# Boundary-score products and sums reworked from four-column chunks to one column at a time, with a double-buffered q load, products kept in xt, and x loaded again for the residual

A Trainium2 kernel in raw Bass, reviewed for correctness before it was run.

## The reference

~~~python
import numpy as np
import jax
import jax.numpy as jnp
def _softmax(x, axis=-1):
    return jax.nn.softmax(x, axis=axis)
def _gelu(x):
    return jax.nn.gelu(x, approximate=True)
def _silu(x):
    return jax.nn.silu(x)
def _sigmoid(x):
    return jax.nn.sigmoid(x)
def _layernorm(x, axis=-1, eps=1e-05):
    m = jnp.mean(x, axis=axis, keepdims=True)
    v = jnp.var(x, axis=axis, keepdims=True)
    return (x - m) / jnp.sqrt(v + eps)
def _scatter_add(tgt, idx, src, axis=0):
    return tgt.at[idx].add(src)
def _segment_sum(src, seg, n):
    return jax.ops.segment_sum(src, seg, n)
kernel_name = 'mk_metaformer_d1_conv_nchw256_r2_3c3033'
def setup_inputs(seed: int=0):
    np.random.seed(seed)
    _w = jnp.asarray
    def _rec_inputs():
        import jax
        import jax.numpy as jnp
        _gk = jax.random.key(seed)
        x = 1.167e-05 + 1 * jax.random.normal(jax.random.fold_in(_gk, 1), (1, 128, 40, 40), jnp.float32)
        return x
    x = _rec_inputs()
    def _L0_conv_setup():
        import jax, jax.numpy as jnp
        import numpy as np
        DIM = 128
        HEADS = 8
        SIZE = 40
        K = 17
        PAD = K // 2
        K2 = K * K
        def _unfold(img, k):
            B, C = (img.shape[0], img.shape[1])
            p = jax.lax.conv_general_dilated_patches(img, (k, k), (1, 1), 'VALID')
            return p.reshape(B, C * k * k, -1)
        key = jax.random.key(seed)
        ks = jax.random.split(key, 4)
        x = jax.random.normal(ks[0], (1, DIM, SIZE, SIZE), dtype=jnp.float32)
        w_qkv = jax.random.normal(ks[1], (3 * DIM, DIM), dtype=jnp.float32) * 0.05
        b_qkv = jnp.zeros((3 * DIM,), dtype=jnp.float32)
        w_proj = jax.random.normal(ks[2], (DIM, DIM), dtype=jnp.float32) * 0.05
        b_proj = jnp.zeros((DIM,), dtype=jnp.float32)
        return {'x': x, 'w_qkv': w_qkv, 'b_qkv': b_qkv, 'w_proj': w_proj, 'b_proj': b_proj}
    _L0_conv_all = _L0_conv_setup()
    _L0_conv_in = {k: v for k, v in _L0_conv_all.items() if k in ('w_qkv', 'b_qkv', 'w_proj', 'b_proj')}
    del _L0_conv_all
    def _L0_ffn_setup():
        import jax, jax.numpy as jnp
        import numpy as np
        NUM_EXPERTS = 8
        TOP_K = 2
        B, S, D = (8, 4096, 128)
        def _moe(tokens, router_w, w1, b1, w2, b2):
            N = tokens.shape[0]
            E = router_w.shape[0]
            logits = tokens.astype(jnp.float32) @ router_w.astype(jnp.float32).T
            probs = jax.nn.softmax(logits, axis=-1)
            rw, re = jax.lax.top_k(probs, TOP_K)
            if TOP_K > 1:
                rw = rw / jnp.maximum(rw.sum(-1, keepdims=True), 1e-12)
            rw = rw.astype(tokens.dtype)
            combine = jnp.zeros((N, E), tokens.dtype).at[jnp.arange(N)[:, None], re].set(rw)
            out = tokens
            for e in range(E):
                h = jax.nn.gelu(tokens @ w1[e] + b1[e], approximate=False)
                y = h @ w2[e] + b2[e]
                out = out + combine[:, e:e + 1] * y
            return out
        key = jax.random.key(seed)
        ks = jax.random.split(key, 4)
        scale = 1.0 / np.sqrt(D).astype(np.float32)
        return {'input_embeddings': jax.random.normal(ks[0], (B, S, D), jnp.float32), 'router_w': jax.random.normal(ks[1], (NUM_EXPERTS, D), jnp.float32) * scale, 'w1': jax.random.normal(ks[2], (NUM_EXPERTS, D, D), jnp.float32) * scale, 'b1': jnp.zeros((NUM_EXPERTS, D), jnp.float32), 'w2': jax.random.normal(ks[3], (NUM_EXPERTS, D, D), jnp.float32) * scale, 'b2': jnp.zeros((NUM_EXPERTS, D), jnp.float32)}
    _L0_ffn_all = _L0_ffn_setup()
    _L0_ffn_in = {k: v for k, v in _L0_ffn_all.items() if k in ('router_w', 'w1', 'b1', 'w2', 'b2')}
    del _L0_ffn_all
    return {'x': x, 'L0_conv_w_qkv': _L0_conv_in['w_qkv'], 'L0_conv_b_qkv': _L0_conv_in['b_qkv'], 'L0_conv_w_proj': _L0_conv_in['w_proj'], 'L0_conv_b_proj': _L0_conv_in['b_proj'], 'L0_ffn_router_w': _L0_ffn_in['router_w'], 'L0_ffn_w1': _L0_ffn_in['w1'], 'L0_ffn_b1': _L0_ffn_in['b1'], 'L0_ffn_w2': _L0_ffn_in['w2'], 'L0_ffn_b2': _L0_ffn_in['b2']}
def reference(x, L0_conv_w_qkv, L0_conv_b_qkv, L0_conv_w_proj, L0_conv_b_proj, L0_ffn_router_w, L0_ffn_w1, L0_ffn_b1, L0_ffn_w2, L0_ffn_b2):
    import jax
    import jax.numpy as jnp
    def _L0_conv_ref(x, w_qkv, b_qkv, w_proj, b_proj):
        import jax, jax.numpy as jnp
        import numpy as np
        DIM = 128
        HEADS = 8
        SIZE = 40
        K = 17
        PAD = K // 2
        K2 = K * K
        def _unfold(img, k):
            B, C = (img.shape[0], img.shape[1])
            p = jax.lax.conv_general_dilated_patches(img, (k, k), (1, 1), 'VALID')
            return p.reshape(B, C * k * k, -1)
        B, C, H, W = x.shape
        L = H * W
        c1 = C // HEADS
        scale = c1 ** (-0.5)
        m = jnp.ones((1, 1, H, W), dtype=x.dtype)
        m = jnp.pad(m, ((0, 0), (0, 0), (PAD, PAD), (PAD, PAD)))
        mask_w = _unfold(m, K).transpose(0, 2, 1)
        xt = x.reshape(B, C, L).transpose(0, 2, 1)
        qkv = xt @ w_qkv.T + b_qkv
        q, k, v = jnp.split(qkv, 3, axis=2)
        q = (q * scale).reshape(B, L, HEADS, c1).transpose(0, 2, 1, 3)
        def windows(t):
            img = t.transpose(0, 2, 1).reshape(B, C, H, W)
            img = jnp.pad(img, ((0, 0), (0, 0), (PAD, PAD), (PAD, PAD)))
            flat = _unfold(img, K)
            tw = flat.reshape(B, K2, C, L).transpose(0, 3, 1, 2)
            tw = tw.reshape(B, L, K2, HEADS, c1).transpose(0, 3, 1, 2, 4)
            return tw
        k_w = windows(k)
        v_w = windows(v)
        attn = jnp.einsum('bhnc,bhnlc->bhnl', q, k_w)
        attn = jax.nn.softmax(attn, axis=-1)
        attn = attn * mask_w[:, None]
        out = jnp.einsum('bhnl,bhnlc->bhnc', attn, v_w)
        out = out.transpose(0, 2, 1, 3).reshape(B, L, C)
        out = out @ w_proj.T + b_proj
        out = out.reshape(B, W, H, C).transpose(0, 3, 1, 2)
        return out
    def _L0_ffn_ref(input_embeddings, router_w, w1, b1, w2, b2):
        import jax, jax.numpy as jnp
        import numpy as np
        NUM_EXPERTS = 8
        TOP_K = 2
        B, S, D = (8, 4096, 128)
        def _moe(tokens, router_w, w1, b1, w2, b2):
            N = tokens.shape[0]
            E = router_w.shape[0]
            logits = tokens.astype(jnp.float32) @ router_w.astype(jnp.float32).T
            probs = jax.nn.softmax(logits, axis=-1)
            rw, re = jax.lax.top_k(probs, TOP_K)
            if TOP_K > 1:
                rw = rw / jnp.maximum(rw.sum(-1, keepdims=True), 1e-12)
            rw = rw.astype(tokens.dtype)
            combine = jnp.zeros((N, E), tokens.dtype).at[jnp.arange(N)[:, None], re].set(rw)
            out = tokens
            for e in range(E):
                h = jax.nn.gelu(tokens @ w1[e] + b1[e], approximate=False)
                y = h @ w2[e] + b2[e]
                out = out + combine[:, e:e + 1] * y
            return out
        b, s, d = input_embeddings.shape
        tokens = input_embeddings.reshape(b * s, d)
        return _moe(tokens, router_w, w1, b1, w2, b2).reshape(b, s, d)
    def _gn(v, G=32, eps=1e-05):
        B_, C_, H_, W_ = v.shape
        g = v.reshape(B_, G, C_ // G, H_, W_)
        m = jnp.mean(g, axis=(2, 3, 4), keepdims=True)
        s = jnp.var(g, axis=(2, 3, 4), keepdims=True)
        return ((g - m) / jnp.sqrt(s + eps)).reshape(v.shape)
    def _ln_c(v, eps=1e-06):
        m = jnp.mean(v, axis=1, keepdims=True)
        s = jnp.var(v, axis=1, keepdims=True)
        return (v - m) / jnp.sqrt(s + eps)
    def _ln_t(v, eps=1e-05):
        m = jnp.mean(v, axis=-1, keepdims=True)
        s = jnp.var(v, axis=-1, keepdims=True)
        return (v - m) / jnp.sqrt(s + eps)
    def _to_tokens(v):
        B_, C_, H_, W_ = v.shape
        return v.reshape(B_, C_, H_ * W_).transpose(0, 2, 1)
    def _from_tokens(t, like):
        B_, C_, H_, W_ = like.shape
        return t.transpose(0, 2, 1).reshape(B_, C_, H_, W_)
    x = x + _L0_conv_ref(_ln_c(x), L0_conv_w_qkv, L0_conv_b_qkv, L0_conv_w_proj, L0_conv_b_proj)
    t = _to_tokens(x)
    t = t + _L0_ffn_ref(_ln_t(t), L0_ffn_router_w, L0_ffn_w1, L0_ffn_b1, L0_ffn_w2, L0_ffn_b2)
    x = _from_tokens(t, x)
    return x
_drawn_inputs = setup_inputs
def setup_inputs(seed=0):
    import zlib
    import numpy as np
    out = dict(_drawn_inputs(seed))
    spreads = {'L0_conv_b_qkv': (0.0, 0.8),
     'L0_conv_b_proj': (0.0, 0.1),
     'L0_ffn_b1': (0.0, 0.326),
     'L0_ffn_b2': (0.0, 0.1)}
    factors = {}
    for name, (base, spread) in spreads.items():
        noise = np.random.default_rng([zlib.crc32(name.encode()), seed]).standard_normal(out[name].shape)
        drawn = base * np.exp(spread * noise) if base else spread * noise
        out[name] = jnp.asarray(drawn.astype(out[name].dtype))
    for name, factor in factors.items():
        out[name] = (out[name] * factor).astype(out[name].dtype)
    return out
~~~

## The kernel before

This version passed the check below.

Parts that the change does not touch are left out, as marked.

~~~python
from contextlib import ExitStack
import numpy as np
import concourse.bass as bass
from concourse import mybir
F32 = mybir.dt.float32
I32 = mybir.dt.int32
ALU = mybir.AluOpType
ACT = mybir.ActivationFunctionType
AX = mybir.AxisListType.X
C = 128
HEADS = 8
HC = C // HEADS
SZ = 40
L = SZ * SZ
K = 17
PAD = K // 2
K2 = K * K
PS = SZ + 2 * PAD
IMG = 3168
IMGP = PS + IMG
SLAB = (PS + 1) * K
NU = 9
FRONT, REAR = C - 1 - K, C - 1
GAP = REAR + FRONT
ZBUF = GAP + C * SLAB
NZK, NZV = 4, 4
SKEW = 1079
BIG = 1e30
Q = 400
NQ = L // Q
NB = 3
NC3 = 3 * C + K
KTW = NU * C + K
GW = 26
YP = SZ + 2 * 8 - 1
NCC = HC - 1
KH = SZ + 8
BOFF = 80
BW = 208
HB = C // 2
TKW = 216
NSPLIT = 4
KIMX = PS * (PS + 1)
NX = SZ + NCC - 1
GX = NX * (PS + 1)
GX0 = 21
XC = 4
NXC = SZ // XC
XE = XC * SZ
GROUPS = ((0, 4), (4, 8), (8, 12), (12, 15))
GIMG = (SZ - 1) * PS + SZ + NCC
TW = 32
NTW = C // TW
TS = TW // HC
NPS = TS + 1
PW, PL = 34, 8
PN = PL + PW * SZ + 4
NR = 23
E8 = 8
TT = 100
NT = L // TT
# ... lines 62 to 112 left out
CAT, CTAB = consts()
# ... lines 114 to 134 left out
def program(nc, x_in, wq_t, wqr_t, wk_t, wv_t, wp_t, bq_rot, bq_n, bkv, bproj, rw_t, w1, b1_t, w2, b2, ctab, out):
    with ExitStack() as ctx:
        def sb(name, cols, dt=F32):
            return ctx.enter_context(nc.sbuf_tensor(name, [C, cols], dt))
        def sem(name):
            return ctx.enter_context(nc.semaphore(name))
        def dram(name, n):
            return nc.dram_tensor(name, [n], F32, kind="Internal")
        def v(t, off, *dims, parts=C, p0=0):
            pitch = t[:].ap[0][0]
            return bass.AP(t[:].tensor, t[:].offset + p0 * pitch + off, [[pitch, parts]] + [list(d) for d in dims])
        def dv(t, off, *dims):
            return bass.AP(t[:].tensor, off, [list(d) for d in dims])
        con = sb("con", CTAB.shape[1])
        def cv(name, *dims, off=0, parts=C):
            o, n = CAT[name]
            return v(con, o + off, *(dims or [(1, n)]), parts=parts)
        kimg, vimg = sb("kimg", IMGP), sb("vimg", IMGP)
        xt, xln = sb("xt", L), sb("xln", NCC * XE)
        qrot, sbd, ebd = sb("qrot", SZ * YP), sb("sbd", SZ * YP), sb("ebd", L)
        wide = sb("wide", L + NX * SZ)
        frot = wide[:, 0:L]
        tok = frot
        lg = wide[:, L:2 * L]
        dkx = wide[:, L:L + NX * SZ]
        qn = frot
        qb = xln
        qy = ebd
        den, rt = sb("den", SZ * NB), sb("rt", SZ * NB)
        uv = [sb(f"uv{i}", SLAB) for i in range(2)]
        skb = sb("skb", 2 * NU * C)
        sk = [skb[:, i * NU * C:(i + 1) * NU * C] for i in range(2)]
        zt = sb("zt", 3 * NU * C)
        slabs = sb("slabs", 2 * NU * C + 2 * KTW + 4 * 8 * KH + 2 * 8 * KH)
        kt = [slabs[:, i * KTW:(i + 1) * KTW] for i in range(2)]
        a0 = 2 * KTW
        sv = [slabs[:, a0 + i * NU * C:a0 + (i + 1) * NU * C] for i in range(2)]
        a0 += 2 * NU * C
        inj, wsplit, wb = [[slabs[:, a0 + (2 * j + i) * 8 * KH:a0 + (2 * j + i + 1) * 8 * KH] for i in range(2)]
                           for j in range(3)]
        scn, exb = sb("scn", 2 * NB * NC3), sb("exb", 2 * NB * NC3)
        ex = [exb[:, i * NB * NC3:(i + 1) * NB * NC3] for i in range(2)]
        lowest = sb("lowest", 2 * NB)
        pm = [sb(f"pm{i}", PN) for i in range(2)]
        mx = [sb(f"mx{i}", 6 * SZ) for i in range(2)]
        pb = sb("pb", 2 * SZ)
        osel = sb("osel", NPS * SZ)
        prb = sb("prb", 2 * L)
        pr = [prb[:, i * L:(i + 1) * L] for i in range(2)]
        kh = [prb[:, i * KTW:(i + 1) * KTW] for i in range(2)]
        kx = prb[:, 0:KIMX]
        kprod, kacc = sb("kprod", NCC * XE), sb("kacc", 2 * XE)
        gk = [[v(scn, i * GX0 * (PS + 1), (1, GX0 * (PS + 1))) for i in range(2)],
              [v(sv[0], i * (GX - GX0 * (PS + 1)), (1, GX - GX0 * (PS + 1))) for i in range(2)]]
        wq2, wqr, wk, wv, wp = sb("wq2", 2 * C), sb("wqr", C), sb("wk", C), sb("wv", C), sb("wp", C)
        gv, gv_own = zt, skb
        qhalf = kimg
        rexp = zt
        bqr, bqn, bk2, bp = sb("bqr", SZ), sb("bqn", 1), sb("bk2", 2), sb("bp", 1)
        rw, b1s, b2s = sb("rw", E8), sb("b1s", E8), sb("b2s", C)
        w1s, w2s = sk
        mean_w = sb("mean_w", C)
        epst = sb("epst", 2)
        stat = sb("stat", 2 * NT)
        hb = [v((kimg, vimg)[e // 4], e % 4 * Q, (1, Q)) for e in range(E8)]
        hw = [v(scn, i * Q, (1, Q)) for i in range(2)]
        combt = sbd
        ps = ctx.enter_context(nc.psum_tensor("ps", [C, 8 * 512], F32))
        def bank(b, *dims, off=0, parts=C, p0=0):
            return v(ps, 512 * b + off, *dims, parts=parts, p0=p0)
        kimd, vimd = dram("kimd", (C + 2 * HC + 1) * KIMX), dram("vimd", (C + 2 * HC) * IMGP)
        qd = dram("qd", C * L)
        zsl = dram("zsl", (NZK + NZV) * ZBUF + GAP)
        frd = dram("frd", 2 * C * L)
        combd = dram("combd", E8 * L)
        names = """x_in w_q w_kv w_late consts const_set zero_img zero_buf gaps_in
            mean_ready centred sq_ready var_ready std_ready rstd_ready rstd_spread normed
            k_ready v_ready k_copied v_copied qn_ready qn_copied qn_out
            bq_scaled qy_ready qy_copied qr_ready qr_copied
            kx_zero kx_copied kx_out vim_out vim_in dk_ready gv_ready qb_zero kmul kadd_part kadd_sum kadd
            zslab zt_ready zt_copied
            qhalf_in slab_copied w_ready inj_ready kt_half kt_turned scores_done shifted exps pt_done mask_ready masked
            kh_zero kh_copied pb_masked eb_red av_done o_used fd_ready
            eb_perm vprod vacc rot_out nat_in zsum rden rexp_ready r_nat att_nat proj_done
            resid logit_ready route comb_ready comb_t comb_copied
            h_ready comb_out c_ready gelu_done weighted y_done y_evac y_sum out_sent""".split()
        S = {n: sem(n) for n in names}
        zstored = [sem(f"zstored{i}") for i in range(2)]
        zskewed = [sem(f"zskewed{i}") for i in range(2)]
        stored = [sem(f"stored{i}") for i in range(2)]
        skewv = [sem(f"skewv{i}") for i in range(2)]
        gk_in = [sem(f"gk_in{i}") for i in range(2)]
        q_in = [sem(f"q_in{i}") for i in range(len(GROUPS))]
        weights_in = [sem(f"weights_in{k}") for k in range(1, NQ)]
        block = ctx.enter_context(nc.Block())
        ZORDER = (0, 1, 2, 3)
        RROWS = ((0, 16, 0), (9, 32, 16), (25, 40, 39))
        ROT = []
        for y in range(SZ):
            if not ROT or K * y // C != K * ROT[-1][0] // C:
                ROT.append([y, y])
            ROT[-1][1] = y + 1
        def zt_bank(n, g):
# ... lines 238 to 240 left out
        def store_slab(eng, b, src, done):
            eng.dma_start(dv(zsl, zrow(b), (SLAB, C), (1, SLAB)), src[:]).then_inc(done, 16)
        def load_skewed(eng, b, dst, off, done):
            eng.dma_start(v(dst, off, (1, SKEW)),
                          dv(zsl, zrow(b) - FRONT, (SLAB + 1, C), (1, SKEW))).then_inc(done, 16)
        def images_out(eng, img, d, done):
            eng.dma_start(dv(d, 0, (IMGP, C), (1, IMGP)), img[:]).then_inc(done, 16)
            eng.dma_start(dv(d, C * IMGP, (IMGP, 2 * HC), (1, IMGP)), v(img, 0, (1, IMGP), parts=2 * HC)).then_inc(done, 16)
        def images_in(eng, d, before, own, done):
            n = 8 * NCC
# ... lines 251 to 253 left out
            eng.dma_start(v(own, 0, (1, GIMG), parts=n),
                          dv(d, K + 1 - HC, (IMGP + 1, NCC), (HC * IMGP, 8), (1, GIMG))).then_inc(done, 16)
        def edges_in(eng, part):
            a, n = ((0, GX0), (GX0, NX - GX0))[part]
            for dst, row in zip(gk[part], (2 * HC + 1, 0)):
                eng.dma_start(v(dst, 0, (1, n * (PS + 1)), parts=8 * NCC),
                              dv(kimd, row * KIMX + (K + 1 - HC + a) * (PS + 1), (KIMX + PS + 1, NCC), (HC * KIMX, 8),
                                 (1, n * (PS + 1)))).then_inc(gk_in[part], 16)
        def live(cc):
            return 8 * (NCC - cc)
        def weight_slab(j, e):
# ... lines 265 to 282 left out
        NROUTE = 26
        @block.sync
        def _(sp):
            sp.wait_ge(S["const_set"], 4)
            for k in range(NQ):
                sp.dma_start(xt[:, k * Q:(k + 1) * Q], x_in[:, k * Q:(k + 1) * Q]).then_inc(S["x_in"], 16)
            sp.dma_start(wk[:], wk_t).then_inc(S["w_kv"], 16)
            sp.dma_start(wv[:], wv_t).then_inc(S["w_kv"], 16)
# ... lines 291 to 297 left out
            n = NZK + NZV + 1
            sp.dma_start(dv(zsl, 0, (ZBUF, n), (1, GAP)), v(pm[0], 0, (1, GAP), parts=n)).then_inc(S["gaps_in"], 16)
            def zk_store(n):
                sp.wait_ge(S["zslab"], n + 1)
                store_slab(sp, ZORDER[n], uv[n & 1], zstored[n & 1])
            def zk_load(n):
                sp.wait_ge(zstored[n & 1], 16 * (n // 2 + 1))
                if n >= 2:
                    sp.wait_ge(S["zt_ready"], 3 * (n - 1))
                load_skewed(sp, ZORDER[n], sk[n & 1], K * ZORDER[n], zskewed[n & 1])
            def q_load(c, g):
                if c == 0:
                    sp.wait_ge(S["qb_zero"], 1)
                    sp.wait_ge(S["qn_out"], 16)
                else:
                    sp.wait_ge(S["kmul"], 4 * (c - 1) + g + 1)
                for cc in range(*GROUPS[g]):
                    n = NCC - cc
                    sp.dma_start(v(qb, cc * XE, (1, XE), parts=8 * n),
                                 dv(qd, cc * L + c * XE, (0, n), (HC * L, 8), (1, XE))).then_inc(q_in[g], 16)
            zk_store(0)
            sp.wait_ge(S["kx_copied"], 1)
            sp.dma_start(dv(kimd, 0, (KIMX, C), (1, KIMX)), kx).then_inc(S["kx_out"], 16)
            sp.dma_start(dv(kimd, C * KIMX, (KIMX, 2 * HC + 1), (1, KIMX)), v(kx, 0, (1, KIMX), parts=2 * HC + 1)
                         ).then_inc(S["kx_out"], 16)
            sp.wait_ge(S["zero_buf"], 4)
            sp.wait_ge(S["gaps_in"], 16)
            zk_load(0)
            sp.wait_ge(S["qn_copied"], NQ)
            sp.dma_start(dv(qd, 0, (L, C), (1, L)), qn).then_inc(S["qn_out"], 16)
            zk_store(1)
            sp.wait_ge(S["kx_out"], 32)
            edges_in(sp, 0)
            zk_load(1)
# ... lines 332 to 348 left out
            def load(x):
                sp.wait_ge(stored[x & 1], 16 * (x // 2 + 1))
                if x < 2:
                    sp.wait_ge(S["dk_ready"], 2)
                else:
                    sp.wait_ge(S["av_done"], x - 1)
                load_skewed(sp, NZK + x % NZV, sv[x & 1], 0, skewv[x & 1])
            store(0)
            store(1)
            load(0)
            load(1)
            for g in range(len(GROUPS)):
                q_load(1, g)
            sp.wait_ge(S["v_copied"], NQ)
            images_out(sp, vimg, vimd, S["vim_out"])
            for i in range(SZ):
                if i + 2 < SZ:
                    store(i + 2)
                if i == 0:
                    q_load(2, 0)
                c, g = divmod(i + 9, XC)
                if c < NXC:
                    q_load(c, g)
                if 2 <= i:
                    load(i)
                if i == SZ - 3:
                    sp.wait_ge(S["kt_turned"], 36)
                    sp.wait_ge(S["vim_out"], 32)
                    sp.wait_ge(S["zt_ready"], 3 * NZK)
                    images_in(sp, vimd, gv, gv_own, S["vim_in"])
            sp.wait_ge(S["gv_ready"], 1)
            sp.dma_start(v(w1s, 0, (C, E8), (1, C)), w1.rearrange("e d f -> d e f")).then_inc(S["w_late"], 16)
            sp.dma_start(v(w2s, 0, (C, E8), (1, C)), w2.rearrange("e d f -> d e f")).then_inc(S["w_late"], 16)
            sp.wait_ge(S["fd_ready"], SZ)
            for i in range(2):
                sp.dma_start(dv(frd, i * C * L, (L, C), (1, L)), frot[:]).then_inc(S["rot_out"], 16)
            sp.wait_ge(S["rot_out"], 32)
            sp.wait_ge(S["inj_ready"], SZ)
            for y0, y1 in ROT:
                r0 = K * y0 % C
                sp.dma_start(v(sbd, y0 * SZ, (SZ, y1 - y0), (1, SZ)),
                             dv(frd, r0 * L + y0 * SZ, (L, C), (K * L + SZ, y1 - y0), (1, SZ))
                             ).then_inc(S["nat_in"], 16)
            sp.wait_ge(S["comb_copied"], NQ)
            sp.dma_start(dv(combd, 0, (L, E8), (1, L)), v(combt, 0, (1, L), parts=E8)).then_inc(S["comb_out"], 16)
            sp.wait_ge(S["comb_out"], 16)
            for k in range(1, NQ - 1):
                sp.dma_start(v(slabs, (k - 1) * Q, (2 * Q, E8), (1, Q)),
                             dv(combd, k * Q, (0, C), (L, E8), (1, Q))).then_inc(weights_in[k - 1], 16)
            for i in range(2):
                sp.dma_start(v((qrot, ebd)[i], 0, (Q, 4), (1, Q)),
                             dv(combd, 4 * i * L + (NQ - 1) * Q, (0, C), (L, 4), (1, Q))).then_inc(weights_in[NQ - 2], 16)
            for k in range(NQ):
                sp.wait_ge(S["y_sum"], k + 1)
                sp.dma_start(out[:, k * Q:(k + 1) * Q], xln[:, k * Q:(k + 1) * Q]).then_inc(S["out_sent"], 16)
            sp.wait_ge(S["out_sent"], 16 * NQ)
        @block.gpsimd
        def _(pool):
            gp = nc.gpsimd
            gp.memset(pm[0][:], 0.0).then_inc(S["zero_buf"], 1)
            gp.memset(kimg[:], 0.0).then_inc(S["zero_img"], 1)
            gp.memset(vimg[:], 0.0).then_inc(S["zero_img"], 1)
            pool.wait_ge(S["x_in"], 16 * NQ)
            pool.dma_start(con[:], ctab).then_inc(S["consts"], 16)
            gp.memset(pm[1][:], 0.0).then_inc(S["zero_buf"], 1)
            for i in range(2):
                gp.memset(sk[i][:], 0.0).then_inc(S["zero_buf"], 1)
            for i in range(2):
                gp.memset(v(sv[i], SKEW, (1, NU * C - SKEW)), 0.0).then_inc(S["zero_buf"], 1)
                gp.memset(v(kt[i], NU * C, (1, K)), 0.0).then_inc(S["zero_buf"], 1)
            gp.memset(qrot[:], 0.0).then_inc(S["zero_buf"], 1)
            gp.memset(sbd[:], 0.0).then_inc(S["zero_buf"], 1)
            pool.wait_ge(S["var_ready"], 1)
            gp.memset(kx, 0.0).then_inc(S["kx_zero"], 1)
            pool.wait_ge(S["qy_ready"], NQ)
            gp.memset(qb[:], 0.0).then_inc(S["qb_zero"], 1)
            def spread(x):
                if x >= 2:
                    pool.wait_ge(S["scores_done"], NB * (x - 1))
                for dst, d0, a, n, b in bands(x):
                    gp.tensor_tensor(v((wb, wsplit)[dst][x & 1], TW * (a - d0), (2 * TW, n), (8, 4), (1, 8)),
                                     cv("band", (8, n), (K, 4), (1, 8), off=BOFF - 7 + x + 4 * a - HB * b),
                                     v((qrot, qhalf)[(a + b) & 1], x * YP + 4 * a, (8, n), (1, 4), (1, 8)), ALU.mult
                                     ).then_inc(S["w_ready"], 1)
            def boundary(x):
                pool.wait_ge(S["kadd"], x // XC + 1)
                gp.tensor_tensor(v(inj[x & 1], 0, (8, KH), (1, 8)), cv("hot_of", (0, KH), (1, 8)),
                                 v(sbd, x * YP, (1, KH), (1, 8)), ALU.mult).then_inc(S["inj_ready"], 1)
            def mask(x):
                if x >= 2:
                    pool.wait_ge(S["masked"], x - 1)
                gp.tensor_tensor(v(mx[x & 1], 0, (SZ, 6), (1, SZ)), cv("rm", (SZ, 6), (1, SZ)),
                                 cv("cm", (SZ, 6), (0, SZ), off=x), ALU.mult).then_inc(S["mask_ready"], 1)
            def boundary_mul(c, g):
                a, z = GROUPS[g]
                pool.wait_ge(q_in[g], 16 * (z - a) * (c + 1))
                if g < 3:
                    pool.wait_ge(S["kadd_sum"], 4 * (c - 1) + max(g, 1))
                else:
                    pool.wait_ge(S["kadd"], c)
                n = 8 * NCC
                gp.tensor_tensor(v(kprod, a * XE, (XE, z - a), (1, XE), parts=n), v(qb, a * XE, (XE, z - a), (1, XE), parts=n),
                                 v(dkx, (c * XC + a) * SZ, (SZ, z - a), (1, XE), parts=n), ALU.mult).then_inc(S["kmul"], 1)
            pool.wait_ge(S["consts"], 16)
            pool.wait_ge(S["qr_copied"], NQ)
            mask(0)
            mask(1)
            pool.wait_ge(S["qhalf_in"], 32)
            spread(0)
            spread(1)
            pool.wait_ge(S["dk_ready"], 2)
            boundary(0)
            boundary(1)
            boundary_mul(1, 0)
            boundary_mul(1, 1)
            for i in range(SZ + 2):
                if 2 <= i + 1 < SZ:
                    spread(i + 1)
                    boundary(i + 1)
                if 2 <= i < SZ:
                    mask(i)
                c, g = divmod(i + 6, XC)
                if (c, g) > (1, 1) and c < NXC:
                    boundary_mul(c, g)
                if i == SZ - 1:
                    pool.wait_ge(S["vim_in"], 32)
                    gp.tensor_tensor(v(gv, 0, (1, GIMG), parts=8 * NCC), v(gv, 0, (1, GIMG), parts=8 * NCC),
                                     v(gv_own, 0, (1, GIMG), parts=8 * NCC), ALU.subtract).then_inc(S["gv_ready"], 1)
            for k in range(NQ):
                pool.wait_ge(S["y_evac"], k + 1)
                gp.tensor_tensor(xln[:, k * Q:(k + 1) * Q], xln[:, k * Q:(k + 1) * Q],
                                 tok[:, k * Q:(k + 1) * Q], ALU.add).then_inc(S["y_sum"], 1)
        def norm_scalar(act, n0, src, dst, eps):
            for k in range(NQ):
# ... lines 483 to 489 left out
        def _(act):
# ... lines 491 to 539 left out
            def half_blocks(x):
                if x == 0:
                    act.wait_ge(S["zt_copied"], 3)
                    act.wait_ge(S["kx_out"], 32)
                else:
                    act.wait_ge(S["kt_turned"], x)
# ... lines 546 to 588 left out
            with act.Fori(1, NQ) as k:
                for e in range(E8):
                    gelu(k, e, 1)
        def norm_tensor(pe, n0, src, waits, between=lambda: None):
            for k in range(NQ):
                for s_, n in waits(k):
# ... lines 595 to 613 left out
        def _(pe):
# ... lines 615 to 617 left out
            for k in range(NQ):
                pe.wait_ge(S["normed"], k + 1)
                mm(bank(k, (1, Q)), wk[:], xln[:, k * Q:(k + 1) * Q], start=True, stop=True).then_inc(S["k_ready"], 1)
            pe.wait_ge(S["w_q"], 80)
            for k in range(NQ):
                mm(bank(4 + k, (1, Q)), wqr[:], xln[:, k * Q:(k + 1) * Q], start=True, stop=True).then_inc(S["qn_ready"], 1)
            for k in range(NQ):
                pe.wait_ge(S["k_copied"], k + 1)
                mm(bank(k, (1, Q)), wv[:], xln[:, k * Q:(k + 1) * Q], start=True, stop=True).then_inc(S["v_ready"], 1)
            for k in range(NQ):
                pe.wait_ge(S["qn_copied"], k + 1)
# ... lines 629 to 733 left out
            for cc in range(NCC):
                n = live(cc)
                for k in range(NQ):
                    pe.wait_ge(S["vprod"], NQ * cc + k + 1)
                    last = mm(bank(4 + k, (1, Q)), cv("sel", (1, C), off=HC - 1 - cc, parts=n),
                              v(pr[cc & 1], k * Q, (1, Q), parts=n), start=(cc == 0), stop=(cc == NCC - 1),
                              skip_group_check=True)
                last.then_inc(S["vacc"], 1)
            pe.wait_ge(S["vprod"], NQ * NCC)
            pe.wait_ge(S["rexp_ready"], NB)
            for k in range(NQ):
# ... lines 745 to 825 left out
        def normalise(dve, n0, k, cen, dst):
            c = slice(k * Q, (k + 1) * Q)
            dve.wait_ge(S["rstd_spread"], n0 + k + 1)
            nc.vector.tensor_tensor(dst[:, c], cen[:, c], bank(4 + k, (1, Q)), ALU.mult).then_inc(S["normed"], 1)
        def norm_vector(dve, n0, src, cen, dst, chunks):
            for k in range(NQ):
                c = slice(k * Q, (k + 1) * Q)
                dve.wait_ge(S["mean_ready"], n0 + k + 1)
                nc.vector.tensor_tensor(cen[:, c], src[:, c], bank(k, (1, Q)), ALU.subtract).then_inc(S["centred"], 1)
            dve.wait_ge(S["std_ready"], n0 // NQ + 1)
            nc.vector.reciprocal(v(stat, NT, (1, NT), parts=TT), v(stat, 0, (1, NT), parts=TT)).then_inc(S["rstd_ready"], 1)
            for k in range(chunks):
                normalise(dve, n0, k, cen, dst)
        @block.vector
        def _(dve):
            tt = nc.vector.tensor_tensor
            nc.vector.memset(mean_w[:], 1.0 / C).then_inc(S["const_set"], 1)
            nc.vector.memset(epst[:, 0:1], 1e-6).then_inc(S["const_set"], 1)
            nc.vector.memset(epst[:, 1:2], 1e-5).then_inc(S["const_set"], 1)
            nc.vector.memset(b2s[:], 0.0).then_inc(S["const_set"], 1)
            dve.wait_ge(S["x_in"], 16 * NQ)
            norm_vector(dve, 0, xt, tok, xln, NQ)
            dve.wait_ge(S["w_q"], 80)
            nc.vector.tensor_scalar(bqr[:], bqr[:], -HC ** -0.5, None, ALU.mult).then_inc(S["bq_scaled"], 1)
            dve.wait_ge(S["bq_scaled"], 1)
            dve.wait_ge(S["normed"], NQ)
            for k in range(NQ):
                dve.wait_ge(S["qn_ready"], k + 1)
                nc.vector.tensor_scalar(v(qn, 10 * k, (1, 10), (SZ, SZ)), bank(4 + k, (SZ, 10), (1, SZ)), bqn[:, 0:1],
                                        -HC ** -0.5, ALU.add, ALU.mult).then_inc(S["qn_copied"], 1)
            dve.wait_ge(S["k_copied"], NQ)
            dve.wait_ge(S["kx_zero"], 1)
            nc.vector.tensor_copy(v(kx, PAD * (PS + 1) + PAD + 1, (PS + 1, SZ), (1, SZ)),
                                  v(kimg, (PAD + 1) * PS + PAD, (1, SZ), (PS, SZ))).then_inc(S["kx_copied"], 1)
            for k in range(NQ):
                dve.wait_ge(S["qy_ready"], k + 1)
                nc.vector.scalar_tensor_tensor(v(qy, k * Q, (SZ, 10), (1, SZ)), bank(4 + k, (SZ, 10), (1, SZ)), -HC ** -0.5,
                                               v(bqr, 10 * k, (1, 10), (0, SZ)), ALU.mult, ALU.add
                                               ).then_inc(S["qy_copied"], 1)
            dve.wait_ge(S["zero_buf"], 10)
            for k in range(NQ):
                dve.wait_ge(S["qr_ready"], k + 1)
                nc.vector.tensor_copy(v(qrot, 10 * k * YP + 7, (YP, 10), (1, SZ)), bank(k, (SZ, 10), (1, SZ))
                                      ).then_inc(S["qr_copied"], 1)
            def edge_difference(part):
                a, z = ((0, GX0), (GX0, NX))[part]
                n = 8 * NCC
                dve.wait_ge(gk_in[part], 32)
                tt(v(dkx, a * SZ, (SZ, z - a), (1, SZ), parts=n),
                   v(gk[part][0], K, (PS + 1, z - a), (1, SZ), parts=n),
                   v(gk[part][1], 0, (PS + 1, z - a), (1, SZ), parts=n), ALU.subtract).then_inc(S["dk_ready"], 1)
            def boundary_add(c, g):
                dve.wait_ge(S["kmul"], 4 * c + g + 1)
                a, z = GROUPS[g]
                row = lambda r, n=2: v(kprod, r * XE, (1, n * XE), parts=8 * NCC)
                acc = lambda n=2, o=0: v(kacc, o * XE, (1, n * XE), parts=8 * NCC)
                if g < 3:
                    tt(row(a), row(a), row(a + 2), ALU.add).then_inc(S["kadd_part"], 1)
                    if g:
                        dve.wait_ge(S["kadd_part"], 3 * c + g + 1)
                        if g > 1:
                            dve.wait_ge(S["kadd_sum"], 4 * c + g - 1)
                        elif c:
                            dve.wait_ge(S["kadd"], c)
                        tt(acc(), row(0) if g == 1 else acc(), row(a), ALU.add).then_inc(S["kadd_sum"], 1)
                else:
                    dve.wait_ge(S["kadd_sum"], 4 * c + 2)
                    tt(acc(), acc(), row(a), ALU.add).then_inc(S["kadd_sum"], 1)
                    dve.wait_ge(S["kadd_sum"], 4 * c + 3)
                    tt(acc(1), acc(1), acc(1, 1), ALU.add).then_inc(S["kadd_sum"], 1)
                    dve.wait_ge(S["kadd_sum"], 4 * c + 4)
                    n = 8 * NCC
                    tt(v(sbd, XC * c * YP + 7, (YP, XC), (1, SZ), parts=n), v(kacc, 0, (SZ, XC), (1, SZ), parts=n),
                       v(kprod, (NCC - 1) * XE, (SZ, XC), (1, SZ), parts=n), ALU.add).then_inc(S["kadd"], 1)
            halves = [0]
            def turn(x):
                todo = turns(x)
                dve.wait_ge(S["zt_copied"], 3 * (todo[-1][2] + 2))
                if x >= 2:
                    dve.wait_ge(S["scores_done"], NB * (x - 1))
                for n, (name, ph, a) in enumerate(todo):
                    if n:
                        last.then_inc(S["kt_half"], 1)
                        halves[0] += 1
                        dve.wait_ge(S["kt_half"], halves[0])
                    last = nc.vector.copy_predicated(v(kt[x & 1], 0, (C, NU), (1, C)),
                                                     cv(name, (9, NU), (1, C), off=(1 - C - ph) % K).bitcast(I32),
                                                     v(zt, a * NU * C, (C, NU), (1, C)))
                last.then_inc(S["kt_turned"], 1)
            def shift(x, g):
# ... lines 916 to 919 left out
                nc.vector.tensor_tensor_reduce(v(scn, i * NC3, (1, NC3)), bank(g, (1, NC3)), cv("pos"), 1.0, 3e38,
                                               ALU.add, ALU.min, lowest[:, i:i + 1]).then_inc(S["shifted"], 1)
            def weigh(x):
                dve.wait_ge(S["pt_done"], x + 1)
# ... lines 924 to 931 left out
                if x >= 1:
                    dve.wait_ge(S["eb_red"], x)
                tt(pb[:], bank(7, (64, 2), (1, SZ), off=128 + 8), v(m_, 4 * SZ, (1, 2 * SZ)), ALU.mult).then_inc(S["pb_masked"], 1)
                tt(v(p_, PL + 24, (HC * PW + 1, 2), (PW, HC), (1, 2), parts=K),
                   bank(7, (2 * HC, 2), (2, HC), (1, 2), off=2, parts=K),
                   v(m_, 3 * SZ, (HC, 2), (1, HC), (0, 2), parts=K), ALU.mult)
                tt(v(p_, PL + 24 + 2 * (HC * PW + 1), (PW, 8), (1, 2), parts=K),
                   bank(7, (2, 8), (1, 2), off=2 + 4 * HC, parts=K),
                   v(m_, 3 * SZ + 2 * HC, (1, 8), (0, 2), parts=K), ALU.mult).then_inc(S["masked"], 1)
                dve.wait_ge(S["pb_masked"], x + 1)
                tt(v(ebd, x, (SZ, SZ)), v(pb, 0, (1, SZ)), v(pb, SZ, (1, SZ)), ALU.add).then_inc(S["eb_red"], 1)
            def pick_out(x):
                dve.wait_ge(S["av_done"], x + 1)
                if x >= 1:
                    dve.wait_ge(S["fd_ready"], x)
                tt(osel[:], bank(6, (1, NPS * SZ)), cv("slot_o"), ALU.mult).then_inc(S["o_used"], 1)
            def pick_sum(x):
                dve.wait_ge(S["o_used"], x + 1)
                nc.vector.tensor_reduce(v(frot, x, (SZ, SZ)), v(osel, 0, (NPS, SZ), (1, NPS)), AX, ALU.add
                                        ).then_inc(S["fd_ready"], 1)
            dve.wait_ge(S["consts"], 16)
            edge_difference(0)
            dve.wait_ge(S["dk_ready"], 1)
            for g, (a, z) in enumerate(GROUPS):
                dve.wait_ge(q_in[g], 16 * (z - a))
                n = 8 * NCC
                tt(v(kprod, a * XE, (XE, z - a), (1, XE), parts=n), v(qb, a * XE, (XE, z - a), (1, XE), parts=n),
                   v(dkx, a * SZ, (SZ, z - a), (1, XE), parts=n), ALU.mult).then_inc(S["kmul"], 1)
            edge_difference(1)
            for g in range(len(GROUPS)):
                boundary_add(0, g)
            dve.wait_ge(S["kx_out"], 32)
            for i in range(2):
                nc.vector.memset(v(kh[i], KTW - C, (1, C), parts=HB, p0=HB), 0.0).then_inc(S["kh_zero"], 1)
            dve.wait_ge(S["kh_zero"], 2)
            turn(1)
            for i in range(SZ + 3):
                if 0 <= i - 3 < SZ:
                    pick_out(i - 3)
                    pick_sum(i - 3)
                if i < SZ:
                    for g in range(NB):
                        shift(i, g)
                if i + 2 < SZ:
                    turn(i + 2)
                if 0 <= i - 1 < SZ:
                    weigh(i - 1)
                if i == 0:
                    boundary_add(1, 0)
                c, g = divmod(i + 5, XC)
                if c < NXC:
                    boundary_add(c, g)
            dve.wait_ge(S["exps"], NB * SZ)
            nc.vector.reciprocal(rt[:], den[:]).then_inc(S["rden"], 1)
            dve.wait_ge(S["gv_ready"], 1)
            for cc in range(NCC):
                n = live(cc)
                if cc >= 2:
                    dve.wait_ge(S["vacc"], cc - 1)
                for k in range(NQ):
                    dve.wait_ge(S["eb_perm"], k + 1)
                    tt(v(pr[cc & 1], k * Q, (SZ, 10), (1, SZ), parts=n), bank(k, (SZ, 10), (1, SZ), parts=n),
                       v(gv, cc + 10 * k * PS, (PS, 10), (1, SZ), parts=n), ALU.mult).then_inc(S["vprod"], 1)
            dve.wait_ge(S["rden"], 1)
            dve.wait_ge(S["vprod"], NQ * NCC)
            for g, (a, z, o) in enumerate(RROWS):
                tt(v(rexp, SZ * o, (SZ, z - a), (1, SZ)), v(rt, g, (0, z - a), (NB, SZ)),
                   cv("row_of", (1, z - a), (0, SZ), off=a - (HC * g - 7)), ALU.mult).then_inc(S["rexp_ready"], 1)
            dve.wait_ge(S["nat_in"], 16 * len(ROT))
            dve.wait_ge(S["vacc"], NCC)
            for k in range(NQ):
                c = slice(k * Q, (k + 1) * Q)
                tt(sbd[:, c], sbd[:, c], bank(4 + k, (1, Q)), ALU.add).then_inc(S["zsum"], 1)
            for k in range(NQ):
                c = slice(k * Q, (k + 1) * Q)
                dve.wait_ge(S["zsum"], k + 1)
                dve.wait_ge(S["r_nat"], k + 1)
                tt(frot[:, c], sbd[:, c], bank(k, (1, Q)), ALU.mult).then_inc(S["att_nat"], 1)
            for k in range(NQ):
                c = slice(k * Q, (k + 1) * Q)
                dve.wait_ge(S["proj_done"], k + 1)
                nc.vector.scalar_tensor_tensor(xt[:, c], bank(k, (1, Q)), bp[:, 0:1], xt[:, c], ALU.add, ALU.add
                                               ).then_inc(S["resid"], 1)
            dve.wait_ge(S["resid"], NQ)
            norm_vector(dve, NQ, xt, tok, xln, 0)
            count = [0]
            def link(ins, last=False, chunk=None):
                count[0] += 1
                ins.then_inc(S["route"], 1)
                if chunk is not None:
                    normalise(dve, NQ, chunk, tok, xln)
                if not last:
                    dve.wait_ge(S["route"], count[0])
# ... lines 1025 to 1065 left out
            def finish(k):
                dve.wait_ge(S["y_done"], (E8 + 1) * k + E8 + 1)
                tt(v(tok, k * Q, (1, Q)), v(xt, k * Q, (1, Q)), bank(4, (1, Q)), ALU.add).then_inc(S["y_evac"], 1)
            for e in range(E8):
                weighted(0, e, 0, bank(2 + (e & 1), (1, Q)))
# ... lines 1071 to 1080 left out
def kernel(x, L0_conv_w_qkv, L0_conv_b_qkv, L0_conv_w_proj, L0_conv_b_proj,
# ... lines 1082 to 1104 left out
    args = [nc.dram_tensor(n, list(a.shape), F32, kind="ExternalInput").ap() for n, a in arrays.items()]
    out = nc.dram_tensor("out", [C, L], F32, kind="ExternalOutput").ap()
# ... lines 1107 to 1110 left out
~~~

## The change

The boundary correction is now made per image column. GpSimd multiplies 15 shifted rows of q with the edge differences for one x, and VectorE folds them with a single strided `tensor_reduce` straight into `sbd`, replacing the chain of pairwise adds per chunk. The q operand gets a second buffer, `qb2`, so that a whole chunk can load while the other is in use. The products live in `xt`, which is idle during attention, and x is read again from DRAM before the residual add, so `kprod`, `kacc` and two semaphore families disappear.

~~~diff
--- before.py
+++ after.py
@@ -157,9 +157,9 @@
         tok = frot
         lg = wide[:, L:2 * L]
         dkx = wide[:, L:L + NX * SZ]
         qn = frot
-        qb = xln
+        qb = [xln]
         qy = ebd
         den, rt = sb("den", SZ * NB), sb("rt", SZ * NB)
         uv = [sb(f"uv{i}", SLAB) for i in range(2)]
         skb = sb("skb", 2 * NU * C)
@@ -182,9 +182,10 @@
         prb = sb("prb", 2 * L)
         pr = [prb[:, i * L:(i + 1) * L] for i in range(2)]
         kh = [prb[:, i * KTW:(i + 1) * KTW] for i in range(2)]
         kx = prb[:, 0:KIMX]
-        kprod, kacc = sb("kprod", NCC * XE), sb("kacc", 2 * XE)
+        qb.append(sb("qb2", NCC * XE))
+        kprod = [xt[:, i * NCC * SZ:(i + 1) * NCC * SZ] for i in range(2)]
         gk = [[v(scn, i * GX0 * (PS + 1), (1, GX0 * (PS + 1))) for i in range(2)],
               [v(sv[0], i * (GX - GX0 * (PS + 1)), (1, GX - GX0 * (PS + 1))) for i in range(2)]]
         wq2, wqr, wk, wv, wp = sb("wq2", 2 * C), sb("wqr", C), sb("wk", C), sb("wv", C), sb("wp", C)
         gv, gv_own = zt, skb
@@ -210,9 +211,9 @@
         names = """x_in w_q w_kv w_late consts const_set zero_img zero_buf gaps_in
             mean_ready centred sq_ready var_ready std_ready rstd_ready rstd_spread normed
             k_ready v_ready k_copied v_copied qn_ready qn_copied qn_out
             bq_scaled qy_ready qy_copied qr_ready qr_copied
-            kx_zero kx_copied kx_out vim_out vim_in dk_ready gv_ready qb_zero kmul kadd_part kadd_sum kadd
+            kx_zero kx_copied kx_out vim_out vim_in dk_ready gv_ready qb_zero kmul kadd
             zslab zt_ready zt_copied
             qhalf_in slab_copied w_ready inj_ready kt_half kt_turned scores_done shifted exps pt_done mask_ready masked
             kh_zero kh_copied pb_masked eb_red av_done o_used fd_ready
             eb_perm vprod vacc rot_out nat_in zsum rden rexp_ready r_nat att_nat proj_done
@@ -223,9 +224,9 @@
         zskewed = [sem(f"zskewed{i}") for i in range(2)]
         stored = [sem(f"stored{i}") for i in range(2)]
         skewv = [sem(f"skewv{i}") for i in range(2)]
         gk_in = [sem(f"gk_in{i}") for i in range(2)]
-        q_in = [sem(f"q_in{i}") for i in range(len(GROUPS))]
+        q_in = [sem(f"q_in{i}") for i in range(2)]
         weights_in = [sem(f"weights_in{k}") for k in range(1, NQ)]
         block = ctx.enter_context(nc.Block())
         ZORDER = (0, 1, 2, 3)
         RROWS = ((0, 16, 0), (9, 32, 16), (25, 40, 39))
@@ -305,17 +306,17 @@
                 if n >= 2:
                     sp.wait_ge(S["zt_ready"], 3 * (n - 1))
                 load_skewed(sp, ZORDER[n], sk[n & 1], K * ZORDER[n], zskewed[n & 1])
             def q_load(c, g):
-                if c == 0:
-                    sp.wait_ge(S["qb_zero"], 1)
+                if c < 2:
+                    sp.wait_ge(S["qb_zero"], 2)
                     sp.wait_ge(S["qn_out"], 16)
                 else:
-                    sp.wait_ge(S["kmul"], 4 * (c - 1) + g + 1)
+                    sp.wait_ge(S["kmul"], XC * (c - 1))
                 for cc in range(*GROUPS[g]):
                     n = NCC - cc
-                    sp.dma_start(v(qb, cc * XE, (1, XE), parts=8 * n),
-                                 dv(qd, cc * L + c * XE, (0, n), (HC * L, 8), (1, XE))).then_inc(q_in[g], 16)
+                    sp.dma_start(v(qb[c & 1], cc * XE, (1, XE), parts=8 * n),
+                                 dv(qd, cc * L + c * XE, (0, n), (HC * L, 8), (1, XE))).then_inc(q_in[c & 1], 16)
             zk_store(0)
             sp.wait_ge(S["kx_copied"], 1)
             sp.dma_start(dv(kimd, 0, (KIMX, C), (1, KIMX)), kx).then_inc(S["kx_out"], 16)
             sp.dma_start(dv(kimd, C * KIMX, (KIMX, 2 * HC + 1), (1, KIMX)), v(kx, 0, (1, KIMX), parts=2 * HC + 1)
@@ -356,22 +357,24 @@
             store(0)
             store(1)
             load(0)
             load(1)
-            for g in range(len(GROUPS)):
+            for g in range(len(GROUPS) - 1):
                 q_load(1, g)
             sp.wait_ge(S["v_copied"], NQ)
             images_out(sp, vimg, vimd, S["vim_out"])
             for i in range(SZ):
                 if i + 2 < SZ:
                     store(i + 2)
-                if i == 0:
-                    q_load(2, 0)
-                c, g = divmod(i + 9, XC)
+                c, g = divmod(i + 7, XC)
                 if c < NXC:
                     q_load(c, g)
                 if 2 <= i:
                     load(i)
+                if i == SZ - 2:
+                    sp.wait_ge(S["kadd"], SZ)
+                    for k in range(NQ):
+                        sp.dma_start(xt[:, k * Q:(k + 1) * Q], x_in[:, k * Q:(k + 1) * Q]).then_inc(S["x_in"], 16)
                 if i == SZ - 3:
                     sp.wait_ge(S["kt_turned"], 36)
                     sp.wait_ge(S["vim_out"], 32)
                     sp.wait_ge(S["zt_ready"], 3 * NZK)
@@ -420,9 +423,10 @@
             gp.memset(sbd[:], 0.0).then_inc(S["zero_buf"], 1)
             pool.wait_ge(S["var_ready"], 1)
             gp.memset(kx, 0.0).then_inc(S["kx_zero"], 1)
             pool.wait_ge(S["qy_ready"], NQ)
-            gp.memset(qb[:], 0.0).then_inc(S["qb_zero"], 1)
+            for i in range(2):
+                gp.memset(qb[i][:], 0.0).then_inc(S["qb_zero"], 1)
             def spread(x):
                 if x >= 2:
                     pool.wait_ge(S["scores_done"], NB * (x - 1))
                 for dst, d0, a, n, b in bands(x):
@@ -430,26 +434,24 @@
                                      cv("band", (8, n), (K, 4), (1, 8), off=BOFF - 7 + x + 4 * a - HB * b),
                                      v((qrot, qhalf)[(a + b) & 1], x * YP + 4 * a, (8, n), (1, 4), (1, 8)), ALU.mult
                                      ).then_inc(S["w_ready"], 1)
             def boundary(x):
-                pool.wait_ge(S["kadd"], x // XC + 1)
+                pool.wait_ge(S["kadd"], x + 1)
                 gp.tensor_tensor(v(inj[x & 1], 0, (8, KH), (1, 8)), cv("hot_of", (0, KH), (1, 8)),
                                  v(sbd, x * YP, (1, KH), (1, 8)), ALU.mult).then_inc(S["inj_ready"], 1)
             def mask(x):
                 if x >= 2:
                     pool.wait_ge(S["masked"], x - 1)
                 gp.tensor_tensor(v(mx[x & 1], 0, (SZ, 6), (1, SZ)), cv("rm", (SZ, 6), (1, SZ)),
                                  cv("cm", (SZ, 6), (0, SZ), off=x), ALU.mult).then_inc(S["mask_ready"], 1)
-            def boundary_mul(c, g):
-                a, z = GROUPS[g]
-                pool.wait_ge(q_in[g], 16 * (z - a) * (c + 1))
-                if g < 3:
-                    pool.wait_ge(S["kadd_sum"], 4 * (c - 1) + max(g, 1))
-                else:
-                    pool.wait_ge(S["kadd"], c)
+            def boundary_mul(x):
+                c, xi = divmod(x, XC)
+                pool.wait_ge(q_in[c & 1], 16 * NCC * (c // 2 + 1))
+                pool.wait_ge(S["kadd"], x - 1)
                 n = 8 * NCC
-                gp.tensor_tensor(v(kprod, a * XE, (XE, z - a), (1, XE), parts=n), v(qb, a * XE, (XE, z - a), (1, XE), parts=n),
-                                 v(dkx, (c * XC + a) * SZ, (SZ, z - a), (1, XE), parts=n), ALU.mult).then_inc(S["kmul"], 1)
+                gp.tensor_tensor(v(kprod[x & 1], 0, (SZ, NCC), (1, SZ), parts=n),
+                                 v(qb[c & 1], xi * SZ, (XE, NCC), (1, SZ), parts=n),
+                                 v(dkx, x * SZ, (SZ, NCC), (1, SZ), parts=n), ALU.mult).then_inc(S["kmul"], 1)
             pool.wait_ge(S["consts"], 16)
             pool.wait_ge(S["qr_copied"], NQ)
             mask(0)
             mask(1)
@@ -457,20 +459,18 @@
             spread(0)
             spread(1)
             pool.wait_ge(S["dk_ready"], 2)
             boundary(0)
+            boundary_mul(2)
             boundary(1)
-            boundary_mul(1, 0)
-            boundary_mul(1, 1)
             for i in range(SZ + 2):
                 if 2 <= i + 1 < SZ:
                     spread(i + 1)
                     boundary(i + 1)
                 if 2 <= i < SZ:
                     mask(i)
-                c, g = divmod(i + 6, XC)
-                if (c, g) > (1, 1) and c < NXC:
-                    boundary_mul(c, g)
+                if i + 3 < SZ:
+                    boundary_mul(i + 3)
                 if i == SZ - 1:
                     pool.wait_ge(S["vim_in"], 32)
                     gp.tensor_tensor(v(gv, 0, (1, GIMG), parts=8 * NCC), v(gv, 0, (1, GIMG), parts=8 * NCC),
                                      v(gv_own, 0, (1, GIMG), parts=8 * NCC), ALU.subtract).then_inc(S["gv_ready"], 1)
@@ -873,31 +873,13 @@
                 dve.wait_ge(gk_in[part], 32)
                 tt(v(dkx, a * SZ, (SZ, z - a), (1, SZ), parts=n),
                    v(gk[part][0], K, (PS + 1, z - a), (1, SZ), parts=n),
                    v(gk[part][1], 0, (PS + 1, z - a), (1, SZ), parts=n), ALU.subtract).then_inc(S["dk_ready"], 1)
-            def boundary_add(c, g):
-                dve.wait_ge(S["kmul"], 4 * c + g + 1)
-                a, z = GROUPS[g]
-                row = lambda r, n=2: v(kprod, r * XE, (1, n * XE), parts=8 * NCC)
-                acc = lambda n=2, o=0: v(kacc, o * XE, (1, n * XE), parts=8 * NCC)
-                if g < 3:
-                    tt(row(a), row(a), row(a + 2), ALU.add).then_inc(S["kadd_part"], 1)
-                    if g:
-                        dve.wait_ge(S["kadd_part"], 3 * c + g + 1)
-                        if g > 1:
-                            dve.wait_ge(S["kadd_sum"], 4 * c + g - 1)
-                        elif c:
-                            dve.wait_ge(S["kadd"], c)
-                        tt(acc(), row(0) if g == 1 else acc(), row(a), ALU.add).then_inc(S["kadd_sum"], 1)
-                else:
-                    dve.wait_ge(S["kadd_sum"], 4 * c + 2)
-                    tt(acc(), acc(), row(a), ALU.add).then_inc(S["kadd_sum"], 1)
-                    dve.wait_ge(S["kadd_sum"], 4 * c + 3)
-                    tt(acc(1), acc(1), acc(1, 1), ALU.add).then_inc(S["kadd_sum"], 1)
-                    dve.wait_ge(S["kadd_sum"], 4 * c + 4)
-                    n = 8 * NCC
-                    tt(v(sbd, XC * c * YP + 7, (YP, XC), (1, SZ), parts=n), v(kacc, 0, (SZ, XC), (1, SZ), parts=n),
-                       v(kprod, (NCC - 1) * XE, (SZ, XC), (1, SZ), parts=n), ALU.add).then_inc(S["kadd"], 1)
+            def boundary_add(x):
+                dve.wait_ge(S["kmul"], x + 1)
+                n = 8 * NCC
+                nc.vector.tensor_reduce(v(sbd, x * YP + 7, (1, SZ), parts=n), v(kprod[x & 1], 0, (1, SZ), (SZ, NCC), parts=n),
+                                        AX, ALU.add).then_inc(S["kadd"], 1)
             halves = [0]
             def turn(x):
                 todo = turns(x)
                 dve.wait_ge(S["zt_copied"], 3 * (todo[-1][2] + 2))
@@ -951,16 +933,16 @@
                                         ).then_inc(S["fd_ready"], 1)
             dve.wait_ge(S["consts"], 16)
             edge_difference(0)
             dve.wait_ge(S["dk_ready"], 1)
-            for g, (a, z) in enumerate(GROUPS):
-                dve.wait_ge(q_in[g], 16 * (z - a))
+            dve.wait_ge(q_in[0], 16 * NCC)
+            for x in range(2):
                 n = 8 * NCC
-                tt(v(kprod, a * XE, (XE, z - a), (1, XE), parts=n), v(qb, a * XE, (XE, z - a), (1, XE), parts=n),
-                   v(dkx, a * SZ, (SZ, z - a), (1, XE), parts=n), ALU.mult).then_inc(S["kmul"], 1)
+                tt(v(kprod[x], 0, (SZ, NCC), (1, SZ), parts=n), v(qb[0], x * SZ, (XE, NCC), (1, SZ), parts=n),
+                   v(dkx, x * SZ, (SZ, NCC), (1, SZ), parts=n), ALU.mult).then_inc(S["kmul"], 1)
+            boundary_add(0)
             edge_difference(1)
-            for g in range(len(GROUPS)):
-                boundary_add(0, g)
+            boundary_add(1)
             dve.wait_ge(S["kx_out"], 32)
             for i in range(2):
                 nc.vector.memset(v(kh[i], KTW - C, (1, C), parts=HB, p0=HB), 0.0).then_inc(S["kh_zero"], 1)
             dve.wait_ge(S["kh_zero"], 2)
@@ -975,13 +957,10 @@
                 if i + 2 < SZ:
                     turn(i + 2)
                 if 0 <= i - 1 < SZ:
                     weigh(i - 1)
-                if i == 0:
-                    boundary_add(1, 0)
-                c, g = divmod(i + 5, XC)
-                if c < NXC:
-                    boundary_add(c, g)
+                if i + 2 < SZ:
+                    boundary_add(i + 2)
             dve.wait_ge(S["exps"], NB * SZ)
             nc.vector.reciprocal(rt[:], den[:]).then_inc(S["rden"], 1)
             dve.wait_ge(S["gv_ready"], 1)
             for cc in range(NCC):
@@ -1006,8 +985,9 @@
                 c = slice(k * Q, (k + 1) * Q)
                 dve.wait_ge(S["zsum"], k + 1)
                 dve.wait_ge(S["r_nat"], k + 1)
                 tt(frot[:, c], sbd[:, c], bank(k, (1, Q)), ALU.mult).then_inc(S["att_nat"], 1)
+            dve.wait_ge(S["x_in"], 32 * NQ)
             for k in range(NQ):
                 c = slice(k * Q, (k + 1) * Q)
                 dve.wait_ge(S["proj_done"], k + 1)
                 nc.vector.scalar_tensor_tensor(xt[:, c], bank(k, (1, Q)), bp[:, 0:1], xt[:, c], ALU.add, ALU.add
~~~

## The check

The check is the build for the chip, then a run in the instruction-level simulator with its race detector on. The run must end, and the outputs must be finite and agree with the reference within bounds. The ways it can end:

A. it passes
B. a data race: two accesses to the same memory (SBUF, PSUM or DRAM) that nothing orders, a PSUM bank conflict among them
C. a semaphore race: a wait that different increments can meet, or an increment or clear that is not ordered with a wait and can change what the wait sees
D. deadlock or hang: instructions wait on each other for ever, whether the build finds the cycle, the simulator stops, or the run times out
E. NaN or inf turns up in an output or on the way
F. wrong values: finite, but they differ from the reference by more than the check allows
G. a read of memory that was never written or still holds another tile's data, or an access out of bounds
H. the build refuses the kernel: no space, an operand or instruction that the hardware rules do not allow, or a check of the builder such as low-precision accumulation
I. the chip stops the program with an error

## The review, before the run

**Indices.** The old product paired `qb[cc*XE + e]` with `dkx[(c*XC + cc)*SZ + e]`. With `e = xi*SZ + y` this is `dkx[(x+cc)*SZ + y]`. The new views `v(qb[c & 1], xi * SZ, (XE, NCC), (1, SZ))` and `v(dkx, x * SZ, (SZ, NCC), (1, SZ))` name the same elements. The reduce reads `(1, SZ), (SZ, NCC)`, so the innermost axis is cc, and it writes 40 values at `x*YP+7`, as before. `pick_sum` already uses this call form. All 15 rows are summed, in fp32.

**Space.** `kprod` takes columns 0..1199 of `xt`, which has 1600. `qb2` needs 2400 columns, and 2720 are freed.

**`kprod` halves.** `boundary_mul(x)` waits `kadd >= x - 1`, so the reduce of x-2 has released that half. `boundary_add(x)` waits `kmul >= x + 1`. Products x = 0, 1 come from VectorE and 2..39 from GpSimd (`boundary_mul(2)`, then `i + 3` for i = 0..36), which makes 40. Adds are 0, 1, then 2..39, also 40. GpSimd's first `kmul` increment follows `kadd >= 1`, which VectorE raises after issuing both of its products. The old code relied on the same VectorE program order.

**`xt` ownership.** Before the first product, VectorE has waited for `x_in`, `mean_ready` and `std_ready`, so the first norm has finished with `xt`. The reload waits `S["kadd"], SZ`. Every product write precedes a `kmul` that a reduce waited for, so all uses of `kprod` come before the DMA. The residual waits `x_in >= 32 * NQ` = 128 = 64 + 64. Visible waits for 64 all lie before `kadd` reaches 40.

**`qb` reuse.** Chunk c goes to `qb[c & 1]` after `kmul >= XC*(c-1)`. That count means x up to 4c-5, the last column of chunk c-2. The `q_in` waits are full totals, 240 per chunk. Chunk c+2 cannot add to the semaphore before the waits for chunk c are past. Both buffers are zeroed and `qb_zero >= 2` guards chunks 0 and 1, so partitions above `8*n` hold zero, not NaN.

**`dkx`.** Products 0 and 1 read rows 0..15, inside the first 21 rows, after `dk_ready >= 1`. GpSimd starts after `dk_ready >= 2`; x = 39 reads up to row 53 of 54.

**`sbd`.** `boundary(x)` reads columns `x*YP`..`x*YP+54` after `kadd >= x + 1`. The next reduce writes the following 55-column row.

**Deadlock, the least certain place.** SP loads (1,3) at i = 0 and (c,g) at i = 4c+g-7, so (9,3) falls at i = 32 and all are issued. At g = 0, SP trip i needs GpSimd trip i-1, the same distance as before. The reverse distance shrank: GpSimd trip j = 4c-3 now needs SP trip j-1, which first passes `store(j+1)`.

While GpSimd waits there, `spread(j+1)`, `boundary(j+1)` and `mask(j)` are done. VectorE can run to just before `boundary_add(j+3)` in trip j+1, so scores through j+1 can complete. For j of 3 or more, SP has always stored slab j+1 before loading j-1, so the slab cannot depend on AV j-1. That closes the cycle unless the omitted TensorE order puts slab j+1 after scores j+2, or the omitted ScalarE order, which places the slab copies, does.

The reload wait at i = 38 needs `boundary_add(39)`, in VectorE trip 37, fed by GpSimd trip 36. Neither needs SP's last load.

**Remaining doubt.** Omitted code could still wait on the old scale of `kadd` or name `kacc`. Nothing visible does.

Chances: A 0.88, B 0.03, C 0.02, D 0.03, E 0.005, F 0.015, G 0.005, H 0.01, I 0.005.

Forecast: A

## The result

The version passed the check. It also gave the right result on a Trainium2 chip.

## Why

The run passed the check and also gave the right result on the chip. No earlier try and no run with a part left out is shown, so the reasons below come from the code.

**Product halves in `xt`.** `kprod[x & 1]` is written for column x and read by the reduce for column x. Before column x overwrites a half, GpSimd waits `pool.wait_ge(S["kadd"], x - 1)`. That count covers reduces 0 to x-2, and x-2 was the last reader of this half. `boundary(x - 2)`, earlier in GpSimd's program, already waits for the same count. With both waits one lower, GpSimd could write the half while that reduce is still reading it (not run).

**Two engines that raise `kmul`.** VectorE makes products 0 and 1, GpSimd makes 2 to 39. After the first reduce has raised `kadd` and `edge_difference(1)` has raised `dk_ready` to 2, product 2 may raise `kmul` before `boundary_add(1)` waits for 2. This is harmless because VectorE issues both its products ahead of that first reduce, and GpSimd's first product waits `kadd >= 1`. Both products therefore stand before any foreign increment. Had the second VectorE product been placed after `edge_difference(1)`, the wait for 2 could have been met by the wrong increment (not run).

**The q buffers.** Chunk c reuses `qb[c & 1]` after `sp.wait_ge(S["kmul"], XC * (c - 1))`. With `XC = 4` this means products 0 to 4c-5 are done, and 4c-5 is the last column of chunk c-2. The readers wait for `16 * NCC * (c // 2 + 1)`, which is 240 for the first chunk in a buffer and 480 for the second. Chunk c+2 starts only after all of chunk c's products, so its increments cannot stand in for chunk c's. Chunks 0 and 1 wait `qb_zero >= 2`; with the old value of 1, nothing in the printed code would order a load into the second buffer after its memset (not run).

**Second use of `xt`.** SP waits `S["kadd"], SZ` before it loads x again. Forty reduces are then done, and each followed the product it reads. The residual waits `32 * NQ` = 128, the sum of two loads of 64. A wait for 64 would already have been met by the first load.

**Scale of `kadd`.** It now rises once per column, not once per chunk. `boundary(x)` was moved to `x + 1` with it. The old `x // XC + 1` would have been met too early, for example at 1 for x = 3, and `sbd` could have been read before its row was written (not run).

**Values.** The new product pairs `qb[cc*XE + xi*SZ + y]` with `dkx[(x + cc)*SZ + y]`, which is the old pairing with the column taken out. The reduce runs over all 15 rows and writes 40 values at `x * YP + 7`. Partitions that no load fills stay zero from the memset.

**Progress.** The first product of chunk c is in GpSimd trip 4c-3, and the last part of that chunk is loaded in SP trip 4c-4. The old distance was three trips, the new one is one. The wait for 40 in SP trip 38 needs the reduce in VectorE trip 37 and the product in GpSimd trip 36, neither of which needs SP's load in trip 39.

The TensorE order, the ScalarE order and the body of `store` are not printed. That the shorter distance closes no cycle is therefore shown by the run ending, not derived in full from code. Whether the change is faster is not shown.

## On a chip

Here the chip run also gave the right result, so nothing is open for that run; it does not show that every other timing is safe. The Trainium skill's page "DMA: Bandwidth & Descriptors" says that only the full semaphore count means all data has landed, and the waits `16 * NCC * (c // 2 + 1)` and `32 * NQ` ask for full counts.

## The review in hindsight

The forecast was right. What decided it was counting each reuse with numbers: "`boundary_mul(x)` waits `kadd >= x - 1`, so the reduce of x-2 has released that half", "128 = 64 + 64", and x up to 4c-5 for the q buffers. Those three cover every buffer that the change puts to new use.

It also saw that `kmul` is raised by two engines and placed GpSimd's first increment after both VectorE products.

One real weakness is the deadlock paragraph. "That closes the cycle unless the omitted TensorE order puts slab j+1 after scores j+2" can be read as saying that a cycle exists, when it means that the cycle is ruled out on a condition. The old distance of three trips is not given either, only that it shrank. The condition could not be checked from the printed lines, and the review gave it a small chance, which was fair.

## What to carry to other kernels

When a semaphore changes its unit, here from one increment per chunk to one per column, recompute every wait on it, in every engine's program. When idle memory is borrowed and then reloaded, check that the reload waits for the last reader and, where both loads raise one semaphore, that the next use waits for the sum of both loads, because the first load has already met the old count. When two engines raise one semaphore, show which increments can meet each wait. For a DMA, wait for the full total, since the Trainium skill's DMA page says a lower value does not tell which bytes have landed.
